# A change to a kernel

A Trainium2 kernel in raw Bass for eight cores. Each change is traced through the code before it is run; then its result is given, and at the end why.

## The inputs

From the reference program:

~~~python
kernel_name = 'mk_vit_tower_cls_d1_tok_img768_r4_4e0fca'
~~~

The reference program's inputs, by name, type and shape, before any split over the cores:

~~~text
x: float32 [64, 224, 224, 3]
cls_tok: float32 [1, 1, 192]
L0_tok_W: float32 [192, 768]
L0_tok_b: float32 [192]
L0_tok_cls_token: float32 [1, 1, 192]
L0_tok_pos_embed: float32 [1, 197, 192]
L0_attn_W_attn: float32 [192, 576]
L0_attn_b_attn: float32 [576]
L0_attn_W_proj: float32 [192, 192]
L0_attn_b_proj: float32 [192]
L0_ffn_phi: float32 [64, 16, 192]
L0_ffn_ln_g: float32 [64, 192]
L0_ffn_ln_b: float32 [64, 192]
L0_ffn_w1: float32 [64, 192, 384]
L0_ffn_b1: float32 [64, 384]
L0_ffn_w2: float32 [64, 384, 192]
L0_ffn_b2: float32 [64, 192]
~~~

## The kernel

This version passes the check below. Parts that the changes do not touch are left out, as marked.

~~~python
from contextlib import ExitStack
import concourse.bass as bass
from concourse import mybir
F32 = mybir.dt.float32
F32R = mybir.dt.float32r
ALU = mybir.AluOpType
ACT = mybir.ActivationFunctionType
AX = mybir.AxisListType
def vit_tower(
    nc: bass.Bass,
    xT_in: bass.AP,
    WT_in: bass.AP,
# ... lines 13 to 25 left out
):
    B, _, KC, TOK = xT_in.shape
    EMB = WT_in.shape[2]
    TT = TOK // 2
# ... lines 30 to 32 left out
    HG = 4
    GROUPS = HEADS // HG
    FC = 96
    NX = 2 * w12_in.shape[0]
    SJ = phiT_in.shape[2]
    SLOTS = 128 * SJ
    NPX = SLOTS // NX
# ... lines 40 to 52 left out
    REST = EMB - 128
    YW = EMB + 1
    GE = NX // SJ
    GX = 2 * GE
    WIDE = 3 * HID
    DEN_BLOCKS = (-(-2 * TOK // 32), -(-TOK // 32))
# ... lines 59 to 61 left out
    with ctx:
        def sb(name, shape, dtype=F32):
            return ctx.enter_context(nc.sbuf_tensor(name, shape, dtype))
        def sbp(phase, name, shape, dtype=F32):
            return phase.enter_context(nc.sbuf_tensor(name, shape, dtype))
        def sem(name):
            return ctx.enter_context(nc.semaphore(name))
        def wait_past(eng, signal, value):
            if value > 0:
                eng.wait_ge(signal, value)
        ctx.enter_context(nc.allow_non_contiguous_dma(reason="rows of a token's features or of a patch"))
        ct_d = nc.dram_tensor("combine_scratch", (B, 128, SJ * TOK), F32, kind="Internal").ap()
        ps = ctx.enter_context(nc.psum_tensor("ps", [128, 8, 512], F32))
        ident = sb("ident", [128, 128])
        minus_half = sb("minus_half", [128, 32])
# ... lines 77 to 83 left out
        h2_all = sb("h2_all", [TT, B, 2, EMB])
# ... lines 85 to 88 left out
        Td_all = [sb(f"Td{u}", [128, SJ, TOK]) for u in range(2)]
# ... lines 90 to 93 left out
        phase_a = ExitStack()
# ... lines 95 to 100 left out
        qk_twice = sbp(phase_a, "qk_twice", [128, 2, GROUPS, TOK])
        q_high = sbp(phase_a, "q_high", [128, GROUPS, TOK], F32R)
        xn1T = sbp(phase_a, "xn1T", [FC + 1, 2, TOK])
        bproj = sbp(phase_a, "bproj", [LOADED, EMB])
        mask = sbp(phase_a, "mask", [TT, CAUS])
        qT = sbp(phase_a, "qT", [128, GROUPS, TOK], F32R)
        k_high = sbp(phase_a, "k_high", [128, GROUPS, TOK], F32R)
        k_rest = sbp(phase_a, "k_rest", [128, GROUPS, TOK], F32R)
        S = sbp(phase_a, "S", [TT, HEADS, CAUS])
        vaug = sbp(phase_a, "vaug", [TT, 2, HEADS, 2 * HS])
# ... lines 111 to 120 stand in the diff
        mv1 = sbp(phase_a, "mv1", [TT, 2, 2])
        ve1 = sbp(phase_a, "ve1", [TT, 2])
        rs1 = sbp(phase_a, "rs1", [TT, 2])
        onT = sbp(phase_a, "onT", [128, GROUPS, TOK])
        st2 = sbp(phase_a, "st2", [TT, 2, 6])
        mv2 = sbp(phase_a, "mv2", [TT, 2, 2])
# ... lines 127 to 135 stand in the diff
        turned = [sbp(phase_a, f"turned{part}", [128, 2, blocks, 32]) for part, blocks in enumerate(DEN_BLOCKS)]
        den, rden = [t_[:, 0, :, :] for t_ in turned], [t_[:, 1, :, :] for t_ in turned]
        tok_four = turned[0][:, :, :, :].rearrange("p u b c -> p (u b c)")[:, 0:SJ // 2 * TOK].rearrange(
            "p (j t) -> p j t", j=SJ // 2)
# ... lines 140 to 142 left out
        def Td(i):
            return Td_all[i % 2]
        def xn2(i):
            return xn2_all[:, 2 * (i % 2):2 * (i % 2) + 2, :]
# ... lines 147 to 152 left out
        phi_loaded = sem("phi_loaded")
# ... lines 154 to 160 left out
        ps_set = sem("ps_set")
# ... lines 162 to 164 left out
        phisq_ready = sem("phisq_ready")
        phisum_ready = sem("phisum_ready")
# ... lines 167 to 173 stand in the diff
            eng.dma_start(xT, xT_in[i]).then_inc(x_loaded, 16)
        def load_w(eng, p):
# ... lines 176 to 178 left out
        def setup_sp(sp):
            for c in range(CHUNKS):
# ... lines 181 to 187 stand in the diff
            for c in range(CHUNKS):
                act.dma_start(WT[:, chunk(c), :], WT_in[:, chunk(c), :]).then_inc(first_loaded[c], 16)
# ... lines 190 to 192 left out
            for dst, src in ((gT, gT_in), (bT, bT_in), (b1T, b1T_in)):
                act.dma_start(dst[:, :, :], src).then_inc(cols_loaded, 16)
        def setup_pool(pool):
            pool.memset(ident[:, :], 0.0).then_inc(pool_set, 1)
            pool.memset(minus_half[:, :], -0.5).then_inc(pool_set, 1)
# ... lines 198 to 201 left out
            pool.affine_select(out=ident[:, :], in_=ident[:, :], compare_op=ALU.not_equal, fill=1.0,
# ... lines 203 to 206 left out
                                   pattern=[[-1, TT]], channel_multiplier=1).then_inc(mask_set, 1)
        def setup_phi_pool(pool):
# ... lines 209 to 215 stand in the diff
            dve.memset(vaug[:, :, :, :], 1.0)
            dve.memset(xn1T[FC:FC + 1, 0, :], 1.0)
            dve.memset(xn2_all[:, :, EMB:], 1.0).then_inc(dve_set, 1)
            dve.wait_ge(ident_set, 1)
            dve.tensor_reduce(parity[:, :], ident[:, :].rearrange("p (s u r) -> p s u r", s=4, u=2)[:, :, 1, :],
# ... lines 221 to 232 stand in the diff
                dve.tensor_reduce(phisum[:, c, :], phisq[:, c, :, :].rearrange("f j (p n) -> f p j n", p=NPX),
                                  AX.XY, ALU.add).then_inc(phisum_ready, 1)
            dve.wait_ge(phisum_ready, 2)
            dve.tensor_scalar(phisum[:, :, :], phisum[:, :, :], EPS_NORM, None, ALU.add).then_inc(phieps_ready, 1)
# ... lines 237 to 244 stand in the diff
        hb_ready = sem("hb_ready")
        st1_ready = sem("st1_ready")
# ... lines 247 to 276 left out
        ve2_ready = sem("ve2_ready")
        rs2_ready = sem("rs2_ready")
# ... lines 279 to 284 stand in the diff
        tfour_ready = sem("tfour_ready")
        ttwo_ready = sem("ttwo_ready")
# ... lines 287 to 308 left out
        LAST_TURN_BANK = (5, 0, 1, 2)
        def seg(bank, width=TOK):
# ... lines 311 to 322 left out
        class pe_att:
            @staticmethod
            def first_embed(pe):
                pe.wait_ge(ps_set, 1)
                for c in range(CHUNKS):
                    pe.wait_ge(first_loaded[c], 32)
                    ks = chunk(c)
                    for t in range(2):
                        for k in range(ks.start, ks.stop):
                            mm = pe.matmul(ps[0:TT, 4 + t, 0:EMB], xT[:, k, t * TT:(t + 1) * TT], WT[:, k, :],
                                           start=(k == 0), stop=(k == KC - 1))
                mm.then_inc(Z_ready, 1)
            @staticmethod
            def embed(pe, i, t):
# ... lines 337 to 342 left out
                for k in range(KC):
                    mm = pe.matmul(ps[0:TT, embed_bank(i), t * EMB:(t + 1) * EMB], xT[:, k, t * TT:(t + 1) * TT],
                                   WT[:, k, :], start=(k == 0), stop=(k == KC - 1))
                if t == 1:
                    mm.then_inc(Z_ready, 1)
            @staticmethod
            def turn(pe, i, src, bank, ready, done):
                if i == 0:
                    pe.wait_ge(ident_set, 1)
                pe.wait_ge(ready, i + 1)
                for t in range(2):
                    for c in range(2):
                        mm = pe.transpose(ps[0:FC, bank, c * TOK + t * TT:c * TOK + (t + 1) * TT],
# ... lines 356 to 361 stand in the diff
                        pe.wait_ge(wqk_loaded, 16)
                    pe.wait_ge(xn1T_copied, i + 1)
                    wait_past(pe, v_copied, i)
                o = ps[:, 4 + j // 2, (j % 2) * TOK:(j % 2 + 1) * TOK]
                for c in range(2):
                    n = FC + 1 - c
                    mm = pe.matmul(o, wqk[0:n, c, j, :], xn1T[0:n, c, :], start=(c == 0), stop=(c == 1))
                mm.then_inc(qk_ready, 1)
            @staticmethod
            def v(pe, i):
                if i == 0:
                    pe.wait_ge(wv_loaded, 16)
                for t in range(2):
                    for c in range(2):
                        n = FC + 1 - c
                        mm = pe.matmul(ps[0:TT, 4, t * EMB:(t + 1) * EMB], xn1T[0:n, c, t * TT:(t + 1) * TT],
                                       wv[0:n, c, :], start=(c == 0), stop=(c == 1))
                mm.then_inc(v_ready, 1)
            @staticmethod
            def scores(pe, i, j):
# ... lines 382 to 389 left out
                for lo, n, qs in ((0, TE, slice(0, TT)), (TE, TOK, slice(TT, TOK))):
                    for k, keys in enumerate((k_high, k_rest)):
                        for g in range(HG):
                            head = slice(32 * g, 32 * (g + 1))
                            mm = pe.matmul(ps[0:TT, g, lo:lo + n], qT[head, j, qs], keys[head, j, 0:n],
                                           start=(k == 0), stop=(k == 1))
                mm.then_inc(S_ready, 1)
            @staticmethod
            def probs_turn(pe, i, j):
# ... lines 399 to 403 left out
                for c in range(3):
                    for g in range(HG):
                        mm = pe.transpose(ps[0:TT, c, g * TT:(g + 1) * TT],
                                          S[:, HG * j + g, c * TT:(c + 1) * TT], ident[0:TT, 0:TT])
                mm.then_inc(PT_ready, 1)
            @staticmethod
            def weigh(pe, i, part, embedded):
# ... lines 411 to 417 left out
                for j in ((0, 1), (2,))[part]:
# ... lines 419 to 422 left out
                    for g in range(HG):
                        mm = pe.matmul(o[32 * g:32 * (g + 1), 1, :], vaug[:, 1, HG * j + g, :], PT[:, 2, HG * j + g, :],
                                       start=False, stop=True)
                mm.then_inc(O_ready, 1)
            @staticmethod
            def proj(pe, i):
# ... lines 429 to 431 left out
                for t in range(2):
                    for j in range(GROUPS):
                        mm = pe.matmul(ps[0:TT, proj_bank(i), t * EMB:(t + 1) * EMB], onT[:, j, t * TT:(t + 1) * TT],
                                       wproj[:, j, :], start=(j == 0), stop=(j == GROUPS - 1))
                mm.then_inc(proj_ready, 1)
        class act_att:
            @staticmethod
            def turn(act, i, dst, bank, ready, done):
# ... lines 440 to 445 stand in the diff
                    act.wait_ge(rest_sign_ready, 1)
                act.wait_ge(qk_spread, i + 1)
                wait_past(act, S_ready, i * GROUPS)
                act.activation(q_high[:, :, :], qk_twice[:, 0, :, :], ACT.Copy, scale=rest_sign[:, 0:1]
                               ).then_inc(q_high_ready, 1)
                act.activation(k_high[:, :, :], qk_twice[:, 1, :, :], ACT.Copy).then_inc(k_high_ready, 1)
            @staticmethod
            def v(act, i):
# ... lines 454 to 457 left out
                act.activation(vaug[:, :, :, 0:HS],
                               ps[0:TT, 4, 0:2 * EMB].rearrange("p (t n r) -> p t n r", t=2, r=HS),
                               ACT.Copy).then_inc(v_copied, 1)
# ... lines 461 to 469 left out
            def probs_turn(act, i, j):
# ... lines 471 to 473 left out
                act.activation(PT[:, :, HG * j:HG * (j + 1), :].rearrange("p c g t -> p c (g t)"),
                               ps[0:TT, 0:3, 0:HG * TT],
                               ACT.Copy).then_inc(PT_copied, 1)
# ... lines 477 to 486 left out
        class dve_att:
            @staticmethod
            def embed(dve, i):
# ... lines 490 to 496 left out
                dve.tensor_tensor(h[:, :, :], z, posb[0:TT, :, :], ALU.add).then_inc(h_ready, 1)
                layernorm_stats(dve, i, h, st1, mv1, h_ready, st1_ready, mv1_ready)
            @staticmethod
            def norm1(dve, i):
# ... lines 501 to 519 left out
            def k(dve, i):
                wait_past(dve, S_ready, i * GROUPS)
                dve.wait_ge(q_high_ready, i + 1)
                dve.scalar_tensor_tensor(out=qT[:, :, :], in0=qk_twice[:, 0, :, :], scalar=parity[:, 0:1],
                                         in1=q_high[:, :, :], op0=ALU.mult, op1=ALU.add).then_inc(q_split, 1)
# ... lines 525 to 528 left out
            def softmax(dve, i, j):
# ... lines 530 to 535 left out
                dve.scalar_tensor_tensor(out=s[:, :, 0:TT],
                                         in0=ps[0:TT, 0:HG, 0:TT],
                                         scalar=-SCALE, in1=mask[:, 0:TT].unsqueeze(1).broadcast_to([TT, HG, TT]),
                                         op0=ALU.mult, op1=ALU.add).then_inc(S_masked, 1)
                dve.scalar_tensor_tensor(out=s[:, :, TT:],
                                         in0=ps[0:TT, 0:HG, TE:TE + TOK],
                                         scalar=-SCALE, in1=mask[:, TT:].unsqueeze(1).broadcast_to([TT, HG, TOK]),
                                         op0=ALU.mult, op1=ALU.add).then_inc(S_masked, 1)
# ... lines 544 to 549 left out
            def weigh(dve, i, part):
                js = (slice(0, 2), slice(2, 3))[part]
                n = 2 * i + part + 1
                bank, blocks, width = weigh_bank(i, 2 * part), DEN_BLOCKS[part], (js.stop - js.start) * TOK
# ... lines 554 to 567 left out
                dve.tensor_tensor(onT[:, js, :].rearrange("p j t -> p (j t)"), ps[:, bank, 0:width],
                                  rden[part][:, :, :].rearrange("p b c -> p (b c)")[:, 0:width],
                                  ALU.mult).then_inc(onT_ready, 1)
            @staticmethod
            def resid(dve, i):
                dve.wait_ge(proj_ready, i + 1)
                dve.wait_ge(hb_ready, i + 1)
                dve.tensor_tensor(h2_all[:, i, :, :],
                                  ps[0:TT, proj_bank(i), 0:2 * EMB].rearrange("p (t e) -> p t e", t=2),
                                  hb[:, :, :], ALU.add).then_inc(h2_ready, 1)
                layernorm_stats(dve, i, h2_all[:, i, :, :], st2, mv2, h2_ready, st2_ready, mv2_ready)
            @staticmethod
# ... lines 580 to 589 stand in the diff
            pool.wait_ge(ve_ready, i + 1)
            wait_past(pool, reader, i)
            pool.tensor_tensor(rs[:, :], ve[:, :], minus_half[0:TT, 0:2], ALU.pow).then_inc(rs_ready, 1)
        def logits_bank(i, k):
            return k if i == B - 1 else (6, 7, 5, 3)[k]
        def tokmax_bank(i):
            return 7 if i == B - 1 else 4 if i == B - 2 else 5
        class pe_moe:
            @staticmethod
            def logits(pe, i, k):
# ... lines 600 to 614 stand in the diff
                pe.wait_ge(tpart_ready, i + 1)
                if i < LAST:
                    pe.wait_ge(E_ready, 2 * i + 1)
                for t in range(2):
                    mm = pe.transpose(ps[0:TT, tokmax_bank(i), t * 128:(t + 1) * 128], tok_part[:, t * TT:(t + 1) * TT],
                                      ident[:, :])
                mm.then_inc(tpartT_ready, 1)
            @staticmethod
            def tokmax_spread(pe, i):
                pe.wait_ge(tdiag_ready, i + 1)
                for t in range(2):
                    mm = pe.matmul(ps[:, tokmax_bank(i), 256 + t * TT:256 + (t + 1) * TT], ones[:, :], tok_diag[:, t, :],
                                   start=True, stop=True)
                mm.then_inc(tbc_ready, 1)
            @staticmethod
            def shifted_turn(pe, i, embedded):
# ... lines 631 to 634 left out
                for t in range(2):
                    for j in range(SJ):
                        mm = pe.transpose(ps[0:TT, 4 + 2 * t + j // 4, (j % 4) * 128:(j % 4 + 1) * 128],
                                          Td(i)[:, j, t * TT:(t + 1) * TT], ident[:, :])
                    mm.then_inc(TdT_ready, 1)
            @staticmethod
            def last_turn(pe, k):
                pe.wait_ge(Td_last_ready, k + 1)
                for t in range(2):
                    for u in range(2):
                        mm = pe.transpose(ps[0:TT, LAST_TURN_BANK[k], (2 * t + u) * 128:(2 * t + u + 1) * 128],
                                          Td(LAST)[:, 2 * k + u, t * TT:(t + 1) * TT], ident[:, :])
                mm.then_inc(TdT_last_ready, 1)
            @staticmethod
            def dispatch(pe, i, k):
# ... lines 650 to 653 left out
                if k >= 2 or i == LAST:
                    pe.wait_ge(xs_ready, i * 4 + k - 1)
# ... lines 656 to 662 stand in the diff
            @staticmethod
            def logits(act, i, k):
                act.wait_ge(LT_ready, i * 4 + k + 1)
# ... lines 666 to 668 left out
                act.activation(LT(i)[:, 2 * k:2 * k + 2, :], seg(logits_bank(i, k)), ACT.Copy).then_inc(LT_copied, 1)
            @staticmethod
            def spread(act, i):
                act.wait_ge(tbc_ready, i + 1)
                wait_past(act, U_ready, i)
                act.activation(tok_bc[:, :], ps[:, tokmax_bank(i), 256:256 + TOK], ACT.Copy).then_inc(tbc_copied, 1)
# ... lines 675 to 678 left out
            @staticmethod
            def dispatch(act, i):
# ... lines 681 to 693 stand in the diff
            def rows(act, i, k):
                act.wait_ge(rz_ready, i * 4 + k + 1)
                o = seg(6 + k % 2, EMB + 1)
                for u in range(2):
# ... lines 698 to 700 left out
                    x_ = act.activation(xs[:, j, :], o[:, u, 0:EMB], ACT.Copy, scale=rz[:, j:j + 1])
                x_.then_inc(xs_ready, 1)
        SLOT_PARTS = (slice(0, SJ // 2), slice(SJ // 2, 3 * SJ // 4), slice(3 * SJ // 4, SJ))
        class dve_moe:
            @staticmethod
            def slotmax(dve, i, part):
                js = SLOT_PARTS[part]
                dve.wait_ge(LT_copied, i * 4 + 2 + part)
                dve.tensor_reduce(slot_max[:, js], LT(i)[:, js, :], AX.X, ALU.max).then_inc(smax_ready, 1)
            @staticmethod
            def shift(dve, i, part):
# ... lines 712 to 715 left out
                dve.tensor_tensor(Td(i)[:, js, :], LT(i)[:, js, :],
                                  slot_max[:, js].unsqueeze(2).broadcast_to([128, js.stop - js.start, TOK]),
                                  ALU.subtract).then_inc(Td_ready, 1)
            @staticmethod
            def last_shift(dve, k):
                js = slice(2 * k, 2 * k + 2)
                dve.wait_ge(LT_copied, LAST * 4 + k + 1)
                dve.tensor_reduce(slot_max[:, js], LT(LAST)[:, js, :], AX.X, ALU.max).then_inc(smax_last_ready, 1)
# ... lines 724 to 726 left out
                dve.tensor_tensor(Td(LAST)[:, js, :], LT(LAST)[:, js, :],
                                  slot_max[:, js].unsqueeze(2).broadcast_to([128, 2, TOK]),
                                  ALU.subtract).then_inc(Td_last_ready, 1)
            @staticmethod
            def tokpart(dve, i):
# ... lines 732 to 746 left out
            def tokmax(dve, i):
                dve.wait_ge(tpartT_ready, i + 1)
                dve.tensor_reduce(tok_max[:, :], ps[0:TT, tokmax_bank(i), 0:256].rearrange("p (t n) -> p t n", t=2), AX.X,
                                  ALU.max).then_inc(tmax_ready, 1)
                dve.wait_ge(tmax_ready, i + 1)
                for t in range(2):
                    d = dve.tensor_scalar(tok_diag[:, t, :], ident[0:TT, 0:TT], tok_max[:, t:t + 1], None,
                                          ALU.mult)
                d.then_inc(tdiag_ready, 1)
            @staticmethod
            def dispatch(dve, i, k):
# ... lines 758 to 769 stand in the diff
        ACT_EARLY = ["e.turn1", "e.squares", "e.qk"]
# ... lines 771 to 777 stand in the diff
                   "m.l3", "a.p2", "a.w0", "a.w1", "m.dturn", "m.x0", "m.x1", "a.proj", "m.x2", "m.x3", "z.turn2",
                   "z.l0", "z.l1", "m.tokmax", "z.d0", "z.l2", "z.x0", "z.d1", "m.spread", "z.l3", "z.x1", "z.d2",
                   "z.d3", "z.x2"]
# ... lines 781 to 789 stand in the diff
                        (0, "a.w1"): (7, 4), (0, "a.proj"): (0, 7)}
        def run_pe(pe, i, parts, order=PE_ORDER):
            for s in order:
# ... lines 793 to 798 left out
                if i == -1 and s == "e.turn1":
                    pe_att.first_embed(pe)
                    pe.wait_ge(ps_set, 2)
                if (i, s) in FILLED_EARLY:
                    bank, times = FILLED_EARLY[i, s]
# ... lines 804 to 815 left out
                elif s == "a.v":
                    pe_att.v(pe, i)
                elif s in ("a.s0", "a.s1", "a.s2"):
                    pe_att.scores(pe, i, int(s[3]))
                elif s in ("a.p0", "a.p1", "a.p2"):
                    pe_att.probs_turn(pe, i, int(s[3]))
                elif s in ("a.w0", "a.w1"):
                    pe_att.weigh(pe, i, int(s[3]), min(i + 2, B))
                elif s == "a.proj":
                    pe_att.proj(pe, i)
# ... lines 826 to 832 stand in the diff
                    pe_moe.tokmax_turn(pe, i - 1)
                elif s == "m.spread":
# ... lines 835 to 841 left out
        def run_act(act, i, parts, order=ACT_ORDER):
            for s in order:
# ... lines 844 to 846 left out
                    run_act(act, i - 1, "m", ["m" + s[1:]])
                if s[0] not in parts:
# ... lines 849 to 854 stand in the diff
                    wait_past(act, v_ready, i + 1)
                    act_att.turn(act, i + 1, xn1T, 5, xn1T_ready, xn1T_copied)
                elif s == "e.qk":
                    act_att.qk(act, i + 1)
                elif s == "e.v":
                    act_att.v(act, i + 1)
                elif s in ("a.s0", "a.s1", "a.s2"):
                    act_att.probs(act, i, int(s[3]))
                elif s in ("a.p0", "a.p1", "a.p2"):
# ... lines 864 to 870 stand in the diff
                    act_moe.spread(act, i - 1)
                elif s[:3] == "m.x":
# ... lines 873 to 879 left out
        def run_dve(dve, i, parts, order=DVE_ORDER):
            for s in order:
# ... lines 882 to 893 left out
                elif s == "e.norm1":
                    dve_att.norm1(dve, i + 1)
                elif s in ("e.spread0", "e.spread1"):
                    dve_att.spread(dve, i + 1, int(s[8]))
                elif s == "e.k":
                    dve_att.k(dve, i + 1)
                elif s in ("a.s0", "a.s1", "a.s2"):
                    dve_att.softmax(dve, i, int(s[3]))
                elif s in ("a.weigh0", "a.weigh1"):
                    dve_att.weigh(dve, i, int(s[7]))
                elif s == "a.proj":
# ... lines 905 to 910 stand in the diff
                    dve_moe.tokpart(dve, i - 1)
                elif s == "m.tokmax":
                    dve_moe.tokmax(dve, i - 1)
                elif s in ("m.c0", "m.c1", "m.c2", "m.c3"):
                    dve_moe.last_shift(dve, int(s[3]))
                elif s in ("m.shift1", "m.shift2"):
# ... lines 917 to 919 left out
        def pool_combine(pool, i):
# ... lines 921 to 926 left out
            for j in range(0, SJ, 2):
                u_ = pool.tensor_tensor(Td(i)[:, j:j + 2, :], LT(i)[:, j:j + 2, :],
                                        tok_bc[:, :].unsqueeze(1).broadcast_to([128, 2, TOK]),
                                        ALU.subtract)
            u_.then_inc(U_ready, 1)
        def pool_shift(pool, i):
# ... lines 933 to 936 left out
            pool.tensor_tensor(Td(i)[:, js, :], LT(i)[:, js, :],
                               slot_max[:, js].unsqueeze(2).broadcast_to([128, js.stop - js.start, TOK]),
                               ALU.subtract).then_inc(Td_first_ready, 1)
# ... lines 940 to 945 stand in the diff
                    pool_combine(pool, i - 1)
            if "e" in parts:
# ... lines 948 to 950 left out
                pool.tensor_tensor(hb[:, :, :], h[:, :, :],
                                   bproj[0:TT, :].unsqueeze(1).broadcast_to([TT, 2, EMB]),
                                   ALU.add).then_inc(hb_ready, 1)
            if "a" in parts:
                pool_rstd(pool, i, mv2, ve2, rs2, mv2_ready, ve2_ready, rs2_ready, xn2_ready)
# ... lines 956 to 963 left out
        def all_turns(eng, run, orders=((), (), ()), setup_phi=None):
# ... lines 965 to 1031 left out
        class pe_expert:
            @staticmethod
            def turn(pe, p):
                pe.wait_ge(ehn_ready, 2 * (p + 1))
                wait_past(pe, ehT_ready, p - 1)
                e = 2 * p % GX
                for c in range(3):
                    mm = pe.transpose(ps[:, turn_bank(p), c * 128:(c + 1) * 128],
                                      ein[2 * p // GX][:, e * EMB + c * 128:e * EMB + (c + 1) * 128], ident[:, :])
                mm.then_inc(eh_turned, 1)
# ... lines 1042 to 1047 left out
            def hidden_wide(pe, p, first):
                w, x = ew1[p % NW], ehT[p % NT]
                for u in range(2):
                    for m in range(HC):
                        mm = pe.matmul(ps[:, hidden_bank(p, u), m * 128:(m + 1) * 128],
                                       w[:, 2 * u, m * 128:(m + 1) * 128], x[:, 2 * u, :],
                                       start=(first and m == 0), stop=(not first and m == HC - 1))
                if not first:
                    mm.then_inc(H_ready, 1)
            @staticmethod
            def hidden_halves(pe, p, first):
                w, x = ew1[p % NW], ehT[p % NT]
                for m in range(HC):
                    for u in range(2):
                        half = slice(u * REST, (u + 1) * REST)
                        mm = pe.matmul(ps[:, hidden_bank(p, u), m * 128:(m + 1) * 128],
                                       w[half, 1, m * 128:(m + 1) * 128], x[half, 1, :],
                                       start=(first and m == 0), stop=(not first and m == HC - 1))
                if not first:
                    mm.then_inc(H_ready, 1)
            @staticmethod
            def outputs(pe, p):
# ... lines 1070 to 1075 left out
                for u in range(2):
                    for c in range(HC):
                        mm = pe.matmul(ps[:, out_bank(p), u * EMB:(u + 1) * EMB], hid[p % 2][:, u, c, :],
                                       ew2[p % NW][:, u, c, :], start=(c == 0), stop=(c == HC - 1))
                mm.then_inc(Y_ready, 1)
# ... lines 1081 to 1090 left out
        class dve_expert:
# ... lines 1092 to 1104 left out
            def norm(dve, n):
                dve.wait_ge(ers_ready, next(g for g, ns in enumerate(BATCHES) if n in ns) + 1)
                dve.tensor_scalar(rows(n), rows(n), emv[:, n, 0:1], ers[:, n:n + 1], ALU.subtract,
                                  ALU.mult).then_inc(ehn_ready, 1)
# ... lines 1109 to 1133 left out
            def bias(dve, j):
                if j % 2 == 0:
                    for u in range(NY):
                        dve.wait_ge(ys_moved[u], (j // 2 + 1) * (GE // NY) * 16)
# ... lines 1138 to 1140 left out
                dve.tensor_tensor(y, y, b2q[:, j, :].unsqueeze(1).broadcast_to([128, B, EMB]), ALU.add).then_inc(biased, 1)
        def pool_rstd_rows(pool, g):
            ns = slice(BATCHES[g].start, BATCHES[g].stop)
            pool.wait_ge(emv_ready, g + 1)
            pool.tensor_tensor(eve[:, ns], emv[:, ns, 1], eps_ln[:, 0:len(BATCHES[g])], ALU.add).then_inc(eve_ready, 1)
            pool.wait_ge(eve_ready, g + 1)
            pool.tensor_tensor(ers[:, ns], eve[:, ns], minus_half[:, 0:len(BATCHES[g])], ALU.pow).then_inc(ers_ready, 1)
        def combine_pe(pe, n, i, js):
            for t in range(2):
                for j in js:
                    if t == 0:
                        pe.wait_ge(biased, j + 1)
                    mm = pe.matmul(ps[0:TT, combine_bank(n) + t, 0:YW], CT_all[i][:, j, t * TT:(t + 1) * TT],
                                   cys[j // 2][:, i, j % 2, :], start=(j == 0), stop=(j == SJ - 1))
            if js.stop == SJ:
                mm.then_inc(comb_ready, 1)
# ... lines 1157 to 1339 left out
HALF = 96
ROWS = 128
LOADED = 112
def lay_out(inputs):
# ... lines 1344 to 1348 left out
    emb = inputs['L0_tok_W'].shape[0]
    experts, npx, _ = inputs['L0_ffn_phi'].shape
    hid = inputs['L0_ffn_w1'].shape[2]
    per_group = ROWS // npx
    groups = experts // per_group
# ... lines 1354 to 1366 left out
        return in_full(np.concatenate([w, np.concatenate([first, np.zeros_like(first)], axis=1)], axis=0))
    def in_full(a):
        return np.pad(a, [(0, LOADED - a.shape[0])] + [(0, 0)] * (a.ndim - 1))
    pos = np.pad(np.asarray(inputs['L0_tok_pos_embed'])[0], ((1, 0), (0, 0)))
    tok = np.concatenate([np.asarray(inputs['cls_tok'])[0], np.asarray(inputs['L0_tok_cls_token'])[0],
                          np.tile(np.asarray(inputs['L0_tok_b'])[None, :], (side * side, 1))], axis=0)
    by_half = [in_full(a.reshape(2, half, emb).transpose(1, 0, 2)) for a in (pos, tok)]
    wp = np.asarray(inputs['L0_attn_W_proj']).reshape(3, 4, emb // 12, emb)
    wp = np.pad(wp, ((0, 0), (0, 0), (0, ROWS // 4 - emb // 12), (0, 0))).reshape(3, ROWS, emb).transpose(1, 0, 2)
    bqk = np.asarray(inputs['L0_attn_b_attn'])[blocks]
    bv = np.asarray(inputs['L0_attn_b_attn'])[2 * emb:]
# ... lines 1378 to 1383 stand in the diff
        'tok': by_half[1],
        'Wqk': with_bias(columns(wa[:, blocks].T, HALF), bqk).reshape(LOADED, emb // HALF, 3, ROWS),
# ... lines 1386 to 1394 stand in the diff
        'b1T': columns(inputs['L0_ffn_b1'], ROWS),
        'b2': np.tile(b2.reshape(per_group, groups, emb), (npx, 1, 1)),
    }
    per = images // CORES
    xs = [np.ascontiguousarray(xT[c * per:(c + 1) * per]) for c in range(CORES)]
    return xs, {k: np.ascontiguousarray(v) for k, v in shared.items()}
def kernel(**inputs):
    import numpy as np
# ... lines 1403 to 1407 left out
    emb = shared['WT'].shape[2]
# ... lines 1409 to 1417 left out
~~~

## The check

Each version is built for the chip and then run in the instruction-level simulator with its race detector on. The run must end, and the outputs must be finite and agree with the reference within bounds. A version can fail by a data race, a semaphore race, a deadlock, NaN or inf, wrong values, a read of memory that it has not written, or a refusal by the build. The simulator fills memory that was never written with NaN and refuses most reads of bytes that still belong to an earlier tile. The race detector takes semaphore waits and drains, with what follows from them, as order. Queue order serves between TensorE's matmuls and transposes, except in the row-tile case below; on another engine it does not order a compute instruction's write after an earlier compute instruction's read, whatever the distance. It also counts as data races, when nothing orders them, two engines on one PSUM bank and 32-partition quadrant, reads included; two matmuls from different row tiles of one tiling mode into one bank and quadrant; and two Pool instructions in which different Q7 cores both read or both write the same 16 partitions, the cores being counted from each operand's start partition. A wait on an engine's compute instruction covers its earlier compute instructions. Most reads of SBUF or PSUM bytes last written under another tensor's name are refused, padding included.

## Change 1, to the kernel above

~~~diff
--- before.py
+++ after.py
@@ -111,10 +111,14 @@
         PT = sbp(phase_a, "PT", [TT, 3, HEADS, TT])
         wproj = sbp(phase_a, "wproj", [128, GROUPS, EMB])
         mn = sbp(phase_a, "mn", [TT, 2, HEADS])
-        phiT = sbp(phase_a, "phiT", [FC, 2, SJ, 128])
+        phiT = sbp(phase_a, "phiT", [128, SJ, 128])
+        phi_high = sbp(phase_a, "phi_high", [128, SJ, 128], F32R)
+        phi_rest = sbp(phase_a, "phi_rest", [128, SJ, 128], F32R)
+        half_sign = sbp(phase_a, "half_sign", [128, 1])
+        upper = sbp(phase_a, "upper", [128, 1])
         rest_sign = sbp(phase_a, "rest_sign", [128, 1])
-        phisum = sbp(phase_a, "phisum", [FC, 2, NPX])
-        phirs = sbp(phase_a, "phirs", [FC, 2, NPX])
+        phisum = sbp(phase_a, "phisum", [128, 2, NPX])
+        phirs = sbp(phase_a, "phirs", [128, 2, NPX])
         parity = sbp(phase_a, "parity", [128, 1])
         hb = sbp(phase_a, "hb", [TT, 2, EMB])
         st1 = sbp(phase_a, "st1", [TT, 2, 6])
@@ -127,9 +131,12 @@
         ve2 = sbp(phase_a, "ve2", [TT, 2])
         rs2 = sbp(phase_a, "rs2", [TT, 2])
         xn2_all = sbp(phase_a, "xn2", [TT, 4, EMB + 1])
-        xn2T = sbp(phase_a, "xn2T", [FC, 2, TOK])
+        xn2_last = sbp(phase_a, "xn2_last", [TT, 2, 2, REST])
+        xn2T = sbp(phase_a, "xn2T", [128, TOK])
+        xn2_high = sbp(phase_a, "xn2_high", [128, TOK], F32R)
+        xn2_rest = sbp(phase_a, "xn2_rest", [128, TOK], F32R)
         slot_max = sbp(phase_a, "slot_max", [128, SJ])
-        E = sbp(phase_a, "E", [TT, 2, SLOTS])
+        E = sbp(phase_a, "E", [128, 2, SLOTS])
         rz = sbp(phase_a, "rz", [128, SJ])
         xT = wbuf[0][:, 0:KC * TOK].rearrange("p (k t) -> p k t", k=KC)
         WT = wbuf[0][:, KC * TOK:KC * (TOK + EMB)].rearrange("p (k e) -> p k e", k=KC)
@@ -167,7 +174,13 @@
         phieps_ready = sem("phieps_ready")
         phirs_ready = sem("phirs_ready")
         phin_ready = sem("phin_ready")
-        phisq = E[0:FC, :, :].rearrange("p c (j q) -> p c j q", j=SJ)
+        phi_high_ready = sem("phi_high_ready")
+        phi_split = sem("phi_split")
+        upper_ready = sem("upper_ready")
+        half_sign_ready = sem("half_sign_ready")
+        phisq = E[:, :, :].rearrange("p c (j q) -> p c j q", j=SJ)
+        phi_twice = Td_all[0][:, :, :].rearrange("p j t -> p (j t)")[:, 0:SLOTS].rearrange("p (j q) -> p j q", j=SJ)
+        phi_parts = (phiT[:, :, :], phi_twice)
         posadd = xn1[:, :, :]
         def load_x(eng, i):
             eng.wait_ge(Z_ready, i)
@@ -181,7 +194,8 @@
                 sp.dma_start(xT[:, chunk(c), :], xT_in[0, :, chunk(c), :]).then_inc(first_loaded[c], 16)
             sp.dma_start(posb[:, :, :], pos_in).then_inc(pos_loaded, 16)
             sp.dma_start(wqk[:, :, :, :], Wqk_in).then_inc(wqk_loaded, 16)
-            sp.dma_start(phiT[:, :, :, :], phiT_in).then_inc(phi_loaded, 16)
+            for c in range(2):
+                sp.dma_start(phi_parts[c], phiT_in[:, c, :, :]).then_inc(phi_loaded, 16)
             sp.dma_start(wproj[:, :, :], W_proj).then_inc(wproj_loaded, 16)
             load_x(sp, 1)
         def setup_act(act):
@@ -209,7 +223,7 @@
             pool.wait_ge(phieps_ready, 1)
             pool.tensor_tensor(phirs[:, :, :].rearrange("f c p -> f (c p)"),
                                phisum[:, :, :].rearrange("f c p -> f (c p)"),
-                               minus_half[0:FC, :], ALU.pow).then_inc(phirs_ready, 1)
+                               minus_half[:, :], ALU.pow).then_inc(phirs_ready, 1)
         def setup_dve(dve):
             dve.memset(ps[:, 0:5, 192:512], 1.0).then_inc(ps_set, 1)
             dve.memset(ps[:, 6:8, 192:448], 1.0).then_inc(ps_set, 1)
@@ -221,12 +235,21 @@
                               AX.XY, ALU.add).then_inc(parity_ready, 1)
             dve.wait_ge(parity_ready, 1)
             dve.tensor_scalar(rest_sign[:, :], parity[:, :], -2.0, 1.0, ALU.mult, ALU.add).then_inc(rest_sign_ready, 1)
+            dve.tensor_reduce(upper[:, :], ident[:, 64:128], AX.X, ALU.add).then_inc(upper_ready, 1)
+            dve.wait_ge(upper_ready, 1)
+            dve.tensor_scalar(half_sign[:, :], upper[:, :], -2.0, 1.0, ALU.mult, ALU.add).then_inc(half_sign_ready, 1)
             dve.wait_ge(pos_loaded, 32)
             dve.tensor_tensor(posb[0:TT, :, :], posb[0:TT, :, :], posadd[0:TT, :, :], ALU.add).then_inc(posb_ready, 1)
         def setup_norms_act(act):
-            act.wait_ge(phi_loaded, 16)
+            act.wait_ge(phi_loaded, 32)
             for c in range(2):
-                act.activation(phisq[:, c, :, :], phiT[:, c, :, :], ACT.Square).then_inc(phisq_ready, 1)
+                act.activation(phisq[:, c, :, :], phi_parts[c], ACT.Square).then_inc(phisq_ready, 1)
+        def setup_phi_act(act):
+            act.wait_ge(phin_ready, 2)
+            act.activation(phi_high[:, :, :], phi_twice, ACT.Copy).then_inc(phi_high_ready, 1)
+        def setup_phi_rest(pool):
+            pool.wait_ge(phi_high_ready, 1)
+            pool.tensor_tensor(phi_rest[:, :, :], phi_twice, phi_high[:, :, :], ALU.subtract).then_inc(phi_split, 1)
         def setup_norms_dve(dve):
             dve.wait_ge(phisq_ready, 2)
             for c in range(2):
@@ -237,8 +260,8 @@
         def setup_phi_dve(dve):
             dve.wait_ge(phirs_ready, 1)
             for c in range(2):
-                v_ = phiT[:, c, :, :].rearrange("f j (p n) -> f j p n", p=NPX)
-                dve.tensor_tensor(v_, v_, phirs[:, c, :].unsqueeze(1).unsqueeze(3).broadcast_to([FC, SJ, NPX, GE]),
+                v_ = phi_parts[c].rearrange("f j (p n) -> f j p n", p=NPX)
+                dve.tensor_tensor(v_, v_, phirs[:, c, :].unsqueeze(1).unsqueeze(3).broadcast_to([128, SJ, NPX, GE]),
                                   ALU.mult).then_inc(phin_ready, 1)
         Z_ready = sem("Z_ready")
         h_ready = sem("h_ready")
@@ -279,6 +302,8 @@
         xn2_ready = sem("xn2_ready")
         xn2T_ready = sem("xn2T_ready")
         xn2T_copied = sem("xn2T_copied")
+        xn2_high_ready = sem("xn2_high_ready")
+        xn2_split = sem("xn2_split")
         LT_ready = sem("LT_ready")
         LT_copied = sem("LT_copied")
         smax_ready = sem("smax_ready")
@@ -356,6 +381,14 @@
                                           src[0:TT, t, c * FC:(c + 1) * FC], ident[0:TT, 0:TT])
                 mm.then_inc(done, 1)
             @staticmethod
+            def turn2(pe, i, bank):
+                pe.wait_ge(xn2_ready, i + 1)
+                for t in range(2):
+                    for c in range(2):
+                        src = xn2(i)[:, t, 0:128] if c == 0 else xn2_last[:, t, :, :].rearrange("p u f -> p (u f)")
+                        mm = pe.transpose(ps[:, bank, c * TOK + t * TT:c * TOK + (t + 1) * TT], src, ident[0:TT, 0:TT])
+                mm.then_inc(xn2T_ready, 1)
+            @staticmethod
             def qk(pe, i, j):
                 if j == 0:
                     if i == 0:
@@ -440,6 +473,14 @@
                 act.wait_ge(ready, i + 1)
                 act.activation(dst[0:FC, :, :], ps[0:FC, bank, 0:2 * TOK].rearrange("p (c t) -> p c t", c=2),
                                ACT.Copy).then_inc(done, 1)
+            @staticmethod
+            def turn2(act, i, bank):
+                if i == 0:
+                    act.wait_ge(half_sign_ready, 1)
+                act.wait_ge(xn2T_ready, i + 1)
+                act.activation(xn2_high[:, :], ps[:, bank, TOK:2 * TOK], ACT.Copy, scale=half_sign[:, 0:1]
+                               ).then_inc(xn2_high_ready, 1)
+                act.activation(xn2T[:, :], ps[:, bank, 0:TOK], ACT.Copy).then_inc(xn2T_copied, 1)
             @staticmethod
             def qk(act, i):
                 if i == 0:
@@ -580,10 +621,20 @@
             def norm2(dve, i):
                 dve.wait_ge(rs2_ready, i + 1)
                 wait_past(dve, Xs_ready, (i - 1) * 4)
+                wait_past(dve, xn2T_ready, i)
+                for t in range(2):
+                    dve.tensor_scalar(xn2_last[:, t, :, :], h2_all[:, i, t, 128:].unsqueeze(1).broadcast_to([TT, 2, REST]),
+                                      mv2[:, t, 0:1], rs2[:, t:t + 1], ALU.subtract, ALU.mult)
                 for t in range(2):
                     s_ = dve.tensor_scalar(xn2(i)[:, t, 0:EMB], h2_all[:, i, t, :], mv2[:, t, 0:1], rs2[:, t:t + 1],
                                            ALU.subtract, ALU.mult)
                 s_.then_inc(xn2_ready, 1)
+            @staticmethod
+            def rest2(dve, i):
+                wait_past(dve, LT_ready, i * 4)
+                dve.wait_ge(xn2_high_ready, i + 1)
+                dve.scalar_tensor_tensor(out=xn2_rest[:, :], in0=ps[:, 5, TOK:2 * TOK], scalar=upper[:, 0:1],
+                                         in1=xn2_high[:, :], op0=ALU.mult, op1=ALU.add).then_inc(xn2_split, 1)
         def pool_rstd(pool, i, mv, ve, rs, mv_ready, ve_ready, rs_ready, reader):
             pool.wait_ge(mv_ready, i + 1)
             pool.tensor_tensor(ve[:, :], mv[:, :, 1], eps_ln[0:TT, 0:2], ALU.add).then_inc(ve_ready, 1)
@@ -600,15 +651,18 @@
                 if k == 0:
                     if i == 0:
                         pe.wait_ge(phin_ready, 2)
+                        pe.wait_ge(phi_split, 1)
                     pe.wait_ge(xn2T_copied, i + 1)
+                    pe.wait_ge(xn2_split, i + 1)
                     if i < B - 1:
                         wait_past(pe, xs_ready, i * 4)
                 if k == 3 and i < LAST:
                     pe.wait_ge(S_masked, (i + 2) * GROUPS * 2)
                 for j in (2 * k, 2 * k + 1):
-                    for c in range(2):
-                        mm = pe.matmul(ps[:, logits_bank(i, k), (j % 2) * TOK:(j % 2 + 1) * TOK], phiT[:, c, j, :],
-                                       xn2T[:, c, :], start=(c == 0), stop=(c == 1))
+                    o = ps[:, logits_bank(i, k), (j % 2) * TOK:(j % 2 + 1) * TOK]
+                    pe.matmul(o, phiT[:, j, :], xn2T[:, :], start=True, stop=False)
+                    pe.matmul(o, phi_high[:, j, :], xn2_rest[:, :], start=False, stop=False)
+                    mm = pe.matmul(o, phi_rest[:, j, :], xn2_rest[:, :], start=False, stop=True)
                 mm.then_inc(LT_ready, 1)
             @staticmethod
             def tokmax_turn(pe, i):
@@ -656,7 +710,7 @@
                 for j in (2 * k, 2 * k + 1):
                     for t in range(2):
                         mm = pe.matmul(ps[:, 6 + k % 2, (j % 2) * (EMB + 1):(j % 2 + 1) * (EMB + 1)],
-                                       E[:, t, j * 128:(j + 1) * 128], xn2(i)[:, t, :],
+                                       E[0:TT, t, j * 128:(j + 1) * 128], xn2(i)[:, t, :],
                                        start=(t == 0), stop=(t == 1))
                 mm.then_inc(Xs_ready, 1)
         class act_moe:
@@ -681,13 +735,13 @@
                 wait_past(act, Xs_ready, i * 4)
                 for t in range(2):
                     act.wait_ge(TdT_ready, 2 * i + t + 1)
-                    act.activation(E[:, t, :], ps[0:TT, 4 + 2 * t:6 + 2 * t, :].rearrange("p k n -> p (k n)"),
+                    act.activation(E[0:TT, t, :], ps[0:TT, 4 + 2 * t:6 + 2 * t, :].rearrange("p k n -> p (k n)"),
                                    ACT.Exp).then_inc(E_ready, 1)
             @staticmethod
             def last_dispatch(act, k):
                 act.wait_ge(TdT_last_ready, k + 1)
                 act.wait_ge(Xs_ready, LAST * 4)
-                act.activation(E[:, :, 2 * k * 128:2 * (k + 1) * 128],
+                act.activation(E[0:TT, :, 2 * k * 128:2 * (k + 1) * 128],
                                ps[0:TT, LAST_TURN_BANK[k], :].rearrange("p (t n) -> p t n", t=2),
                                ACT.Exp).then_inc(E_last_ready, 1)
             @staticmethod
@@ -758,12 +812,12 @@
                 n = i * 4 + k + 1
                 dve.wait_ge(Xs_ready, n)
                 dve.reciprocal(rz[:, 2 * k:2 * k + 2], seg(6 + k % 2, EMB + 1)[:, :, EMB]).then_inc(rz_ready, 1)
-        PE_ORDER = ["a.s0", "a.v", "n.x3", "a.s1", "e.embed0", "e.embed1", "m.turn2", "a.s2", "m.l0", "m.l1", "m.l2",
+        PE_ORDER = ["a.s0", "a.v", "n.x3", "a.s1", "e.embed0", "m.turn2", "e.embed1", "a.s2", "m.l0", "m.l1", "m.l2",
                     "a.p0", "e.turn1", "m.l3", "e.q0", "e.q1", "e.q2", "a.p1", "m.dturn", "a.w0", "a.p2", "m.tokmax",
                     "m.x0", "a.w1", "m.x1", "m.spread", "a.proj", "m.x2"]
         ACT_ORDER = ["a.s0", "m.turn2", "a.s1", "m.l0", "m.l1", "m.l2", "a.p0", "e.turn1", "m.l3", "a.s2", "a.p1",
                      "m.dturn", "a.p2", "e.qk", "m.spread", "m.x0", "m.x1", "m.x2", "e.v", "m.combine", "m.x3"]
-        DVE_ORDER = ["a.s0", "n.x3", "a.s1", "m.norm2", "e.embed", "a.s2", "e.norm1", "m.slot0", "m.slot1", "m.shift1",
+        DVE_ORDER = ["a.s0", "n.x3", "m.norm2", "a.s1", "m.rest2", "e.embed", "a.s2", "e.norm1", "m.slot0", "m.slot1", "m.shift1",
                      "m.slot2", "m.shift2", "e.spread0", "e.spread1", "m.tokpart", "a.weigh0", "m.tokmax", "a.weigh1",
                      "m.x0", "e.k", "a.proj", "m.x1", "m.x2"]
         PE_EARLY = ["e.turn1", "e.q0", "e.q1", "e.q2"]
@@ -771,7 +825,7 @@
         DVE_EARLY = ["e.embed", "e.norm1", "e.spread0", "e.spread1", "e.squares", "e.k"]
         PE_FIRST = ["e.embed0", "e.embed1", "a.s0", "a.v", "a.s1", "a.s2", "a.p0", "e.turn1", "a.p1", "e.q0", "e.q1",
                     "a.w0", "e.q2", "a.p2", "a.w1", "a.proj"]
-        ACT_FIRST = ["a.s0", "a.s1", "a.p0", "a.v", "e.turn1", "a.p1", "a.s2", "a.p2", "e.qk", "e.v"]
+        ACT_FIRST = ["a.s0", "a.s1", "a.p0", "a.v", "e.turn1", "a.p1", "a.s2", "a.p2", "e.qk", "e.phi", "e.v"]
         DVE_FIRST = ["e.embed", "a.s0", "a.s1", "a.s2", "e.norm1", "e.phi", "a.weigh0", "e.spread0", "e.spread1",
                      "a.weigh1", "e.k", "a.proj"]
         PE_LAST = ["a.s0", "a.v", "n.x3", "a.s1", "m.turn2", "a.s2", "m.l0", "a.p0", "m.l1", "a.p1", "m.l2",
@@ -781,9 +835,9 @@
         ACT_LAST = ["a.s0", "m.turn2", "a.s1", "m.l0", "a.p0", "a.s2", "m.l1", "a.p1",
                     "m.l2", "m.l3", "a.p2", "m.dturn", "m.x0", "m.x1", "m.x2", "z.turn2", "m.x3", "z.l0", "z.l1",
                     "z.d0", "z.l2", "z.x0", "z.d1", "m.spread", "z.l3", "z.x1", "z.d2", "z.d3", "z.x2", "z.x3"]
-        DVE_LAST = ["a.s0", "n.x3", "m.norm2", "a.s1", "a.s2", "m.slot0", "m.slot1", "m.shift1", "m.slot2",
+        DVE_LAST = ["a.s0", "n.x3", "m.norm2", "a.s1", "m.rest2", "a.s2", "m.slot0", "m.slot1", "m.shift1", "m.slot2",
                     "m.shift2", "a.weigh0", "a.weigh1", "m.x0", "m.x1", "a.proj", "m.x2", "z.norm2", "m.x3",
-                    "m.tokpart", "z.c0", "z.c1", "m.tokmax", "z.c2", "z.x0", "z.c3", "z.x1"]
+                    "z.rest2", "m.tokpart", "z.c0", "z.c1", "m.tokmax", "z.c2", "z.x0", "z.c3", "z.x1"]
         FILLED = {"m.turn2": 2, "a.s2": 3, "m.l0": 5}
         FILLED_EARLY = {(-1, "e.turn1"): (7, 12), (-1, "e.q0"): (7, 4), (0, "e.embed0"): (7, 3), (0, "a.s1"): (7, 5),
                         (0, "a.s2"): (7, 8), (0, "a.p0"): (7, 8), (0, "e.turn1"): (7, 4), (0, "a.p2"): (7, 3),
@@ -826,7 +880,7 @@
                 elif s == "m.turn2":
                     if i < B:
                         wait_past(pe, tbc_copied, i - 1)
-                    pe_att.turn(pe, i - 1, xn2(i - 1), 5, xn2_ready, xn2T_ready)
+                    pe_att.turn2(pe, i - 1, 5)
                 elif s[:3] == "m.l":
                     pe_moe.logits(pe, i - 1, int(s[3]))
                 elif s == "m.tokmax":
@@ -849,6 +903,8 @@
                     continue
                 if s == "e.squares":
                     setup_norms_act(act)
+                elif s == "e.phi":
+                    setup_phi_act(act)
                 elif s == "a.v":
                     act_att.v(act, i)
                 elif s == "e.turn1":
@@ -864,7 +920,7 @@
                     act_att.probs_turn(act, i, int(s[3]))
                 elif s == "m.turn2":
                     wait_past(act, LT_ready, (i - 1) * 4)
-                    act_att.turn(act, i - 1, xn2T, 5, xn2T_ready, xn2T_copied)
+                    act_att.turn2(act, i - 1, 5)
                 elif s[:3] == "m.l":
                     act_moe.logits(act, i - 1, int(s[3]))
                 elif s == "m.spread":
@@ -905,6 +961,8 @@
                     dve_att.resid(dve, i)
                 elif s == "m.norm2":
                     dve_att.norm2(dve, i - 1)
+                elif s == "m.rest2":
+                    dve_att.rest2(dve, i - 1)
                 elif s in ("m.slot0", "m.slot1", "m.slot2"):
                     dve_moe.slotmax(dve, i - 1, int(s[6]))
                 elif s == "m.tokpart":
@@ -940,6 +998,8 @@
         def run_pool(pool, i, parts):
             if "e" in parts:
                 pool_rstd(pool, i + 1, mv1, ve1, rs1, mv1_ready, ve1_ready, rs1_ready, xn1_ready)
+            if i == 0:
+                setup_phi_rest(pool)
             if "m" in parts:
                 pool_shift(pool, i - 1)
                 if i < LAST:
@@ -1378,6 +1438,8 @@
     w1 = np.asarray(inputs['L0_ffn_w1']).reshape(-1, 3, ROWS, hid).transpose(0, 2, 1, 3)
     w2 = np.asarray(inputs['L0_ffn_w2']).reshape(experts // 2, 2, hid // ROWS, ROWS, emb).transpose(0, 3, 1, 2, 4)
     b2 = np.asarray(inputs['L0_ffn_b2']).reshape(groups // 2, per_group, 2, emb).transpose(1, 0, 2, 3)
+    phi = np.asarray(inputs['L0_ffn_phi']).reshape(groups // 2, per_group, 2, npx, emb)
+    phi = phi.transpose(4, 0, 2, 3, 1).reshape(emb, groups, ROWS)
     shared = {
         'WT': columns(inputs['L0_tok_W'], ROWS),
         'pos': by_half[0],
@@ -1386,9 +1448,7 @@
         'Wv': with_bias(columns(wa[:, 2 * emb:].T, HALF), bv),
         'W_proj': wp,
         'b_proj': in_full(np.tile(np.asarray(inputs['L0_attn_b_proj'])[None, :], (half, 1))),
-        'phiT': np.asarray(inputs['L0_ffn_phi']).reshape(groups // 2, per_group, 2, npx, emb // HALF, HALF
-                                                         ).transpose(5, 4, 0, 2, 3, 1).reshape(
-                                                             HALF, emb // HALF, groups, ROWS),
+        'phiT': np.stack([phi[:ROWS], np.concatenate([phi[ROWS:], phi[ROWS:]], axis=0)], axis=1),
         'gT': np.asarray(inputs['L0_ffn_ln_g']).reshape(-1, 3, ROWS).transpose(2, 1, 0),
         'bT': np.asarray(inputs['L0_ffn_ln_b']).reshape(-1, 3, ROWS).transpose(2, 1, 0),
         'w12': np.concatenate([w1.reshape(experts // 2, ROWS, -1), w2.reshape(experts // 2, ROWS, -1)], axis=2),
~~~

### Trace

1. The diff, hunk by hunk.
 - Allocation: `phiT` becomes [128, SJ, 128]. New are `phi_high`, `phi_rest`, `half_sign`, `upper`, `xn2_last`, `xn2_high` and `xn2_rest`. `xn2T` becomes [128, TOK]; `phisum`, `phirs` and `E` grow to 128 partitions.
 - Semaphores: `phi_high_ready`, `phi_split`, `upper_ready`, `half_sign_ready`, `xn2_high_ready`, `xn2_split`. `phi_twice` is a view of `Td_all[0]`.
 - Setup: two phi DMAs, `phi_loaded` wait 32, `upper`/`half_sign` on DVE, the split on ACT and Pool.
 - Bank 5: `turn2` on PE and ACT, `rest2` on DVE.
 - `norm2` writes `xn2_last`; logits use three matmuls per j; `E` is sliced to `0:TT`.
 - Order lists move `e.embed1` and `m.norm2` and add `rest2` and `e.phi`. The host layout gives `phiT` a stacked second part.

2. Shapes. REST is EMB-128 and FC is 96 over two chunks, so EMB is 192 and REST 64. `xn2_last[:, t]` flattened is 2*64 = 128 columns, so both transposes give [128, TT]. The host takes phi[:128] and phi[128:192] twice, giving [128, 2, groups, 128]; each `phiT_in[:, c, :, :]` matches [128, SJ, 128]. The view needs SJ*128 elements of SJ*TOK. The matching `minus_half[:, :]` is [128, 32] against 2*NPX columns, the same width as before. These agree.

3. Is the algebra right? `upper` sums `ident[:, 64:128]`: 0 on partitions 0-63, 1 on 64-127. `half_sign` is +1, then -1. `xn2_high` is high(x) below, -high(x) above. `rest2` computes upper*x + xn2_high: high(x) below and x-high(x) above. With phi's last 64 features on both halves, `phi_high` times this gives ph*(xh+xr), and `phi_rest` gives pr*(xh+xr). The first matmul adds features 0-127. The sum is the complete logit, so values are sound.

4. Who writes `phi_twice` before it is read, and who overwrites it? The DMA writes it under `Td_all[0]`. ACT waits `phi_loaded` 32, the full total of two DMAs, before the squares. DVE waits `phisq_ready` 2, and its in-place scaling follows `phirs_ready`. ACT `setup_phi_act` waits `phin_ready` 2; Pool waits `phi_high_ready` 1. The later write of `Td(0)` on Pool or DVE depends on logits of image 0, and `pe.wait_ge(phi_split, 1)` precedes those. This reuse is ordered.

5. `upper` is read by the next DVE op after `dve.wait_ge(upper_ready, 1)`. ACT reads `half_sign` after `half_sign_ready` 1. `rest2` reads `upper` on DVE, long after that same wait. Closed.

6. Can the new orders form a cycle? At step 1, DVE does a.s0, norm2 (needs `rs2_ready` 1), a.s1, rest2. PE runs a.s0, a.v, a.s1, embed0, turn2 (needs `xn2_ready` 1), embed1. ACT runs a.s0, turn2, a.s1. DVE norm2 precedes softmax 1 and needs only Pool's rs2. PE's turn2 precedes only work that DVE asks for after rest2. In turn 0, ACT `e.phi` follows `e.qk`, and Pool's `hb` follows `phi_high_ready`; DVE needs `hb_ready` in `a.proj`, its last entry. No cycle appears in the printed lines.

7. `norm2` writes `xn2_last`; the old copy was read by the preceding `turn2`. `wait_past(dve, xn2T_ready, i)` covers that: for image 1 it waits 1, for image 0 nothing. `xn2_high` is rewritten by ACT after `wait_past(act, LT_ready, (i - 1) * 4)`; the earlier reader, rest2 of the previous image, was required by logits through `xn2_split`. `xn2_rest` is rewritten after `LT_ready` i*4. Ordered.

8. Bank 5 is next: which engines touch it, and when? ACT issues:
 `act.activation(xn2_high[:, :], ps[:, bank, TOK:2 * TOK], ...).then_inc(xn2_high_ready, 1)`
 then `act.activation(xn2T[:, :], ps[:, bank, 0:TOK], ACT.Copy).then_inc(xn2T_copied, 1)`.
 The bank is 5. DVE issues `dve.wait_ge(xn2_high_ready, i + 1)` and then reads `in0=ps[:, 5, TOK:2 * TOK]`.
 Image 0: `xn2_high_ready` reaches 1 when the first activation ends. At that moment the second ACT instruction starts reading bank 5 on partitions 0-127, while DVE is released to read bank 5 on partitions 0-127. Columns 0..TOK-1 and TOK..2*TOK-1 are disjoint, but the bank and all four quadrants are shared.

9. Does another wait separate the two reads? One would be a DVE wait on `xn2T_copied` i+1 before rest2, or an ACT wait on `xn2_split` before the second copy. `rest2` has `wait_past(dve, LT_ready, i * 4)`, which for image 0 is skipped and for image 1 is 4, covering image 0's logits only. The item before it on DVE, softmax 1, waits on scores; PE's printed order issues a.s1 before turn2, so scores 1 imply nothing about the xn2T copy. A wait on the first ACT instruction covers earlier ones, not the following one. The only printed waiter on `xn2T_copied` is PE in logits. The head of `run_dve` is left out, but the branch calls `dve_att.rest2(dve, i - 1)` directly.

10. The Trainium skill's page on PSUM says that ScalarE and VectorE reading one bank and quadrant together raise `PSUM_COLLISION`, reads against reads and disjoint columns included. The check counts it too. A middle image and the last (`z.turn2` with `z.rest2`) have the same pair of instructions.

11. Remaining places. `E[0:TT]` slices match their old ranges. The logit group uses `start=True` only on its first matmul. Operand pairs are F32 with F32 and F32R with F32R. DVE's rest2 has one PSUM tensor input. Net SBUF growth is a few KiB, and the total cannot be formed from the printed lines.

12. Weighing: the unordered ACT and DVE reads of bank 5 recur for every image and need no unusual schedule. A space refusal is possible but unsupported, and values and waits elsewhere hold. The forecast is a data race through a PSUM bank conflict, met first at image 0's `rest2`.

Verdict before the run: it fails with a data race (chance of passing: 6 in 100).

### Result

The version failed with a data race.

~~~text
PsumBankConflict: PSUM bank conflict (core 0): DVE READ(ps) and the earlier Activation READ(ps) both use PSUM bank 5, partitions 0-31, and nothing orders them: the earlier instruction is Activation instruction #57 and engine DVE is only synchronized with Activation instructions through #56.
Prior Instruction I-3535 : ACT Activation out=[dt.float32@xn2T_set:[[198, 128], [1, 198]]] in=[dt.float32@ps_set+2560:[[4096, 128], [1, 198]], 0, 1, 0] func=ActivationFunctionType.Copy  update:S[xn2T_copied]++1
Current Instruction I-4536 : DVE TensorScalarPtr wait:S[xn2_high_ready]>=1 out=[dt.float32r@xn2_rest_set:[[198, 128], [1, 198]]] in=[dt.float32@ps_set+2758:[[4096, 128], [1, 198]], dt.float32@upper_set:[[1, 128], [1, 1]], dt.float32r@xn2_high_set:[[198, 128], [1, 198]]] op0=AluOpType.mult reverse0=False op1=AluOpType.add reverse1=False apply_transpose=False is_tensor_scalar_addr=False is_scalar_tensor_tensor=True is_tensor_tensor_scan=False negate_second_output=False  update:S[xn2_split]++1
  Fi
~~~

## Trying a fix

Steps 8 and 9 found this fault. Activation #57 is the `xn2T` copy out of bank 5; #56 is the `xn2_high` activation that DVE's `xn2_high_ready` >= 1 covers. `rest2` needs `xn2T_copied` as well, and `z.rest2` shares that method.

~~~diff
--- before.py
+++ after.py
@@ -634,4 +634,5 @@
                 wait_past(dve, LT_ready, i * 4)
                 dve.wait_ge(xn2_high_ready, i + 1)
+                dve.wait_ge(xn2T_copied, i + 1)
                 dve.scalar_tensor_tensor(out=xn2_rest[:, :], in0=ps[:, 5, TOK:2 * TOK], scalar=upper[:, 0:1],
                                          in1=xn2_high[:, :], op0=ALU.mult, op1=ALU.add).then_inc(xn2_split, 1)
~~~

The new wait puts both ACT reads of bank 5 before the DVE read, for every image. ACT issues the second copy directly after the first with no wait between, so no cycle arises. The next `xn2T_copied` increment follows logits that waited on `xn2_split`, so the semaphore is ordered. PE reaches logits before reusing bank 5 in the printed orders. A second fault in left-out lines, such as the filler matmuls, remains possible. Chance of passing: 83 in 100.

The patched version passed the check.

The run confirms that the added wait orders the reads of bank 5 and that no later fault was hidden; the patched version was not run on a chip. It cures the fault and gives up the overlap of `rest2` with ACT's second copy. The forecast's "PE reaches logits before reusing bank 5 in the printed orders" leans on left-out lines: `e.embed1` stands between `m.turn2` and `m.l0`, and `embed_bank` is not printed.

## Why change 1 failed

Two engines may not be on one PSUM bank and quadrant together, reads included and whatever the columns. The rule comes from the check's text and the Trainium skill's page on PSUM. Before the change, ACT alone copied the turned `xn2` out of bank 5, in one activation, so no DVE read stood beside it.

A chip could be harmed too if the two reads overlap. Whether they overlap there is not run.

The trace in hindsight. The forecast was right, by the true cause. Steps 8 and 9 decided it.

Step 6 pairs the `hb` that follows `phi_high_ready` with turn 0's `a.proj`, which does not need it. Turn 0's `resid` waits for count 1, image 0's `hb`. The `hb` issued after `setup_phi_rest` likely belongs to image 1 and is needed in turn 1, where `DVE_ORDER` has `a.proj` third from last. The absence of a cycle stands.

Step 4's order of the `Td(0)` overwrite rests partly on left-out waits. Step 11 left the space total open. The failing version reached the simulator and the patched version passed, which settles space, values and deadlock.

To carry over. When a change makes a second engine read a PSUM bank that ACT copies out in several instructions, check that its read is ordered against each of those copies that shares a 32-partition quadrant with it, even if the columns are disjoint and it only needs the first. A wait on the last copy does this; making the later copies wait for the read would also order them.
